# A change to a kernel

A Trainium2 kernel in raw Bass. Each change is traced through the code before it is run; then its result is given, and at the end why.

## The inputs

From the reference program:

~~~python
kernel_name = 'mk_adaln_d1_jaxref_r8_7e6d00'
_drawn_inputs = setup_inputs
def setup_inputs(seed: int=0):
    np.random.seed(seed)
    _w = jnp.asarray
    def _L0_attn_setup():
        import jax, jax.numpy as jnp
        import numpy as np
        B, S, D = (8, 256, 128)
        EPS = 1e-07
        def _loc_weights(steps):
            idx = jnp.arange(steps)
            location = jnp.abs(idx[None, :] - idx[:, None]).astype(jnp.float32)
            lw = 1.0 / (location + EPS) * (location != 0).astype(jnp.float32)
            return lw
        key = jax.random.key(seed)
        kx, kw = jax.random.split(key)
        x = jax.random.normal(kx, (B, S, D), dtype=jnp.float32)
        limit = float(np.sqrt(6.0 / (D + D)))
        W = jax.random.uniform(kw, (D, D), dtype=jnp.float32, minval=-limit, maxval=limit)
        b = jnp.zeros((D,), dtype=jnp.float32)
        return {'x': x, 'W': W, 'b': b}
    _L0_attn_in = _L0_attn_setup()
    def _L0_ffn_setup():
        import jax, jax.numpy as jnp
        import numpy as np
        D_MODEL, D_FF, N_EXPERTS, TOP_K = (128, 512, 8, 2)
        BATCH, SEQ = (2, 256)
        key = jax.random.key(seed)
        ks = jax.random.split(key, 10)
        s = 0.02
        return {'x': jax.random.normal(ks[0], (BATCH, SEQ, D_MODEL), jnp.float32), 'Wg': jax.random.normal(ks[1], (D_MODEL, N_EXPERTS), jnp.float32) * s, 'W1': jax.random.normal(ks[2], (N_EXPERTS, D_MODEL, D_FF), jnp.float32) * s, 'b1': jnp.zeros((N_EXPERTS, D_FF), jnp.float32), 'W2': jax.random.normal(ks[3], (N_EXPERTS, D_FF, D_MODEL), jnp.float32) * s, 'b2': jnp.zeros((N_EXPERTS, D_MODEL), jnp.float32), 'Ws1': jax.random.normal(ks[4], (D_MODEL, D_FF), jnp.float32) * s, 'bs1': jnp.zeros((D_FF,), jnp.float32), 'Ws2': jax.random.normal(ks[5], (D_FF, D_MODEL), jnp.float32) * s, 'bs2': jnp.zeros((D_MODEL,), jnp.float32)}
    _L0_ffn_in = _L0_ffn_setup()
    _L0_c = _w((lambda *s: np.random.randn(*s).astype(np.float32) * 0.05)(8, 128))
    _L0_wmod = _w((lambda *s: np.random.randn(*s).astype(np.float32) * 0.05)(128, 6 * 128) * 128 ** (-0.5))
    _d = {'L0_attn_x': _L0_attn_in['x'], 'L0_attn_W': _L0_attn_in['W'], 'L0_attn_b': _L0_attn_in['b'], 'L0_ffn_Wg': _L0_ffn_in['Wg'], 'L0_ffn_W1': _L0_ffn_in['W1'], 'L0_ffn_b1': _L0_ffn_in['b1'], 'L0_ffn_W2': _L0_ffn_in['W2'], 'L0_ffn_b2': _L0_ffn_in['b2'], 'L0_ffn_Ws1': _L0_ffn_in['Ws1'], 'L0_ffn_bs1': _L0_ffn_in['bs1'], 'L0_ffn_Ws2': _L0_ffn_in['Ws2'], 'L0_ffn_bs2': _L0_ffn_in['bs2'], 'L0_c': _L0_c, 'L0_wmod': _L0_wmod}
    _x0 = _d['L0_attn_x']
    _d['L0_attn_x'] = jax.random.normal(jax.random.fold_in(jax.random.key(seed), 1), (8, 1024, 128), dtype=_x0.dtype)
    del _x0
    return _d
def setup_inputs(seed=0):
    import zlib
    import numpy as np
    out = dict(_drawn_inputs(seed))
    spreads = {'L0_attn_b': (0.0, 0.8),
     'L0_ffn_b1': (0.0, 0.8),
     'L0_ffn_b2': (0.0, 0.462),
     'L0_ffn_bs1': (0.0, 0.8),
     'L0_ffn_bs2': (0.0, 0.336)}
    factors = {'L0_attn_W': 8.0,
     'L0_ffn_Wg': 2.872,
     'L0_ffn_W1': 5.207,
     'L0_ffn_W2': 4.073,
     'L0_ffn_Ws1': 3.706,
     'L0_ffn_Ws2': 2.849}
    for name, (base, spread) in spreads.items():
        noise = np.random.default_rng([zlib.crc32(name.encode()), seed]).standard_normal(out[name].shape)
        drawn = base * np.exp(spread * noise) if base else spread * noise
        out[name] = jnp.asarray(drawn.astype(out[name].dtype))
    for name, factor in factors.items():
        out[name] = (out[name] * factor).astype(out[name].dtype)
    return out
~~~

## The kernel

This version passes the check below. Parts that the changes do not touch are left out, as marked.

~~~python
from contextlib import ExitStack
import numpy as np
import concourse.bass as bass
from concourse import mybir
F32 = mybir.dt.float32
F32R = mybir.dt.float32r
I32 = mybir.dt.int32
U32 = mybir.dt.uint32
ALU = mybir.AluOpType
ACT = mybir.ActivationFunctionType
AX = mybir.AxisListType
P = 128
B, S, D = 8, 1024, 128
G = S // P
T = B * S
E, F = 8, 512
C = F // P
HALVES = 2
PART = C // HALVES
TILE = 512
SMALL = 256
K = TILE // P
REGION = T + SMALL
ROW = D + 2
LARGE_TILES = 24
SMALL_TILES = (2 * T - LARGE_TILES * TILE) // SMALL + E - 1
ROW_TILES = LARGE_TILES + SMALL_TILES
SPARE = E * REGION
X_ROWS = SPARE + SMALL
Z_ROWS = 2 * T
NOWHERE = 2 * Z_ROWS
W2_AT, B1_AT, B2_AT = F, F + C * D, F + C * D + C
PACK = B2_AT + D
# ... lines 34 to 37 left out
FRONT = 8
RING = 3
CYCLE = 2 * RING
CYCLES = (ROW_TILES + 1) // CYCLE
# ... lines 42 to 46 left out
def sent_before(i, pos):
    n = 16 * (TILE + SMALL) // P * i
    return n if pos < RING else n + 16 * rows_of(pos - RING) // P
# ... lines 50 to 57 left out
        self.eng, self.sem, self.start, self.n = eng, sem, start, 0
    def __call__(self, ins, wait=True):
# ... lines 60 to 65 left out
def adaln_moe(nc, x, c_t, wmod, w_att, b_att, wg, packs, out):
    with ExitStack() as ctx:
# ... lines 68 to 71 left out
        def sem(name):
            return ctx.enter_context(nc.semaphore(name))
        rows_x = nc.dram_tensor("rows_x", [X_ROWS, ROW], F32).ap()
        rows_z = nc.dram_tensor("rows_z", [Z_ROWS, D], F32).ap()
        mod_rows = nc.dram_tensor("mod_rows", [B, 5, D], F32).ap()
        ident = sb("ident", [P, P])
        before = sb("before", [P, P])
# ... lines 79 to 91 left out
        w_shared = sb("w_shared", [P, PACK])
        w_ring = sb("w_ring", [P, RING * PACK])
        wmod_sb = w_ring[:, 0:MOD]
        mod = sb("mod", [P, B, 5, D])
        mod_col = sb("mod_col", [D, 4, B])
        res = sb("res", [P, B * G, D])
# ... lines 98 to 107 left out
        rows_all = sb("rows_all", [P, NORMAL + S + ROWS + NORMAL])
        last_xhat = rows_all[:, 0:S].rearrange("p (g d) -> p g d", g=G)
        xhat2 = rows_all[:, NORMAL:NORMAL + S].rearrange("p (g d) -> p g d", g=G)
        row_2 = rows_all[:, NORMAL + S:NORMAL + S + ROWS].rearrange("p (g r) -> p g r", g=G)
        others = rows_all[:, NORMAL + S + ROWS:NORMAL + S + ROWS + NORMAL].rearrange("p (g d) -> p g d", g=G)
        w_exp = [w_ring[:, i * PACK:(i + 1) * PACK] for i in range(RING)]
        w_exp += [rows_all[:, i * PACK:(i + 1) * PACK] for i in range(CYCLE - RING)]
        normal = [a.rearrange("p (g d) -> p g d", g=G) for a in
                  (w_ring[:, PACK:PACK + NORMAL], w_ring[:, PACK + NORMAL:PACK + 2 * NORMAL], rows_all[:, 0:NORMAL])]
        work = sb("work", [P, 4 * S + 2 * G * ROW])
        prob = work[:, 0:4 * S].rearrange("p (t s) -> p t s", t=4)
        mod_8 = work[0:B, 4 * S:4 * S + MOD].rearrange("p (m d) -> p m d", d=D)
        half_sign = work[0:B, 4 * S + MOD:4 * S + MOD + 2 * D].rearrange("p (m d) -> p m d", d=D)
        h_hi, h_lo, q_hi, q_lo = ([sb(f"{n}{i}", [D, S], F32R) for i in range(2)] for n in ("h_hi", "h_lo", "q_hi", "q_lo"))
# ... lines 122 to 126 left out
        last_1 = work[:, 4 * S:4 * S + G * ROW].rearrange("p (g r) -> p g r", g=G)
        last_2 = work[:, 4 * S + G * ROW:4 * S + 2 * G * ROW].rearrange("p (g r) -> p g r", g=G)
# ... lines 129 to 136 left out
        earlier = prefix[2][:, G // 2 - 1:G // 2 + G, :]
# ... lines 138 to 140 left out
        slot = [sb(f"slot{i}", [P, 2, G], I32) for i in range(2)]
# ... lines 142 to 148 left out
        count_i = sb("count_i", [P, E], I32)
        tiles_i = sb("tiles_i", [P, E], I32)
# ... lines 151 to 156 left out
        table_e = sb("table_e", [P, LARGE_TILES, 2], I32)
        table_r = sb("table_r", [P, LARGE_TILES, 2], I32)
        pad_at = sb("pad_at", [P, E], I32)
        small_at = RING * K * ROW
# ... lines 161 to 165 left out
        for i in range(RING):
            tile_x.append(lw[:, i * K * ROW:(i + 1) * K * ROW].rearrange("p (k r) -> p k r", r=ROW))
            tile_x.append(small_rows[i].rearrange("p (k r) -> p k r", r=ROW))
        tags = [sb(f"tags{i}", [P, rows_of(i) // P, 2]) for i in range(CYCLE)]
        xt_hi, xt_lo = ([h_hi[par][:, i * TILE:(i + 1) * TILE] for par in range(2)] for i in range(2))
        w1_hi, w1_lo = ([h_lo[par][:, i * F:(i + 1) * F] for par in range(2)] for i in range(2))
        hidden = [work[:, i * C * TILE:(i + 1) * C * TILE].rearrange("p (c n) -> p c n", c=C) for i in range(RING)]
        tile_y = [sb(f"tile_y{i}", [P, K, D]) for i in range(RING)]
        h_f = [tile_y[i][:, :, :].rearrange("p k d -> p (k d)") for i in range(2)]
        score = ps("score", [P, 4, 512])
        value = ps("value", [P, 3, 512])
        misc = ps("misc", [P, 512])
        yacc = [value[:, 0, :], value[:, 1, :], misc[:, :]]
        xt_ps = value[:, 2, :]
# ... lines 180 to 256 left out
        table_ready = sem("table_ready")
        padded = sem("padded")
        x_loaded = [sem(f"x_loaded{i}") for i in range(CYCLE)]
        w_loaded = [sem(f"w_loaded{i}") for i in range(CYCLE)]
        xt_ps_ready = sem("xt_ps_ready")
        x_hi_ready = sem("x_hi_ready")
        x_split = sem("x_split")
        w_hi_ready = sem("w_hi_ready")
        w_split = sem("w_split")
        tagged = sem("tagged")
        up_ready = sem("up_ready")
        hidden_ready = sem("hidden_ready")
        down_ready = sem("down_ready")
# ... lines 270 to 275 stand in the diff
        bias_step = sem("bias_step")
        fin_ready = sem("fin_ready")
        stored = sem("stored")
        x_v = x.rearrange("(b p g) d -> p b (g d)", b=B, p=P, g=G)
        out_v = out.rearrange("(b p g) d -> b p (g d)", b=B, p=P, g=G)
        z_v = rows_z.rearrange("(k b p g) d -> b p k (g d)", k=2, b=B, p=P, g=G)
        ROUTE, CHOOSE = 20, 8
        z_at = [h2_t[:, 0:2 * S], h2_t[:, 2 * S:4 * S], work[:, 4 * S:6 * S],
                rows_all[:, 0:2 * S], rows_all[:, 2 * S:4 * S], w_ring[:, 0:2 * S]]
        z_order = [b for i in range(B // 2) for b in (B // 2 + i, i)]
        z_slot = {b: z_at[i % len(z_at)] for i, b in enumerate(z_order)}
        fin_parts = [p for i in range(B // 2 - 1) for p in ((B // 2 + i, 0), (i, None), (B // 2 + i, 1))]
        fin_parts += [(B // 2 - 1, None), (B - 1, 0), (B - 1, 1)]
        block = ctx.enter_context(nc.Block())
        def wait(eng, on, count):
            if not isinstance(count, int) or count > 0:
                eng.wait_ge(on, count)
# ... lines 293 to 297 left out
        def wait_alone(eng, *waits):
            for on, v in waits:
                wait(eng, on, v)
# ... lines 301 to 303 left out
        def _(sp):
            for b in range(B):
                if b == 1:
                    sp.wait_ge(cond_loaded, 32)
                sp.dma_start(res[:, b * G:(b + 1) * G, :].rearrange("p g d -> p (g d)"), x_v[:, b, :]).then_inc(x_in[min(b, 2)], 16)
            sp.dma_start(w_shared[:, :], packs[E]).then_inc(shared_loaded, 16)
            def load_weights(j, pos):
                e = sp.value_load(table_e[0:1, :, :].rearrange("p m o -> p (m o)")[:, bass.ds(j, 1)], min_val=0, max_val=E - 1)
                sp.dma_start(w_exp[pos][:, :], packs[bass.ds(e, 1), :, :].rearrange("e p n -> (e p) n")).then_inc(w_loaded[pos], 16)
            def load_rows(j, pos):
                n = rows_of(pos)
                r = sp.value_load(table_r[0:1, :, :].rearrange("p m o -> p (m o)")[:, bass.ds(j, 1)], min_val=0, max_val=X_ROWS - n)
                sp.dma_start(tile_x[pos][:, :, :].rearrange("p k r -> p (k r)"),
                             rows_x[bass.ds(r, n), :].rearrange("(p k) r -> p (k r)", p=P)).then_inc(x_loaded[pos], 16)
            sp.wait_ge(const_ready, 1)
            sp.dma_start(rows_x[SPARE:X_ROWS, :].rearrange("(p k) r -> p (k r)", p=P),
                         pad_rows[:, :, :].rearrange("p k r -> p (k r)")).then_inc(padded, 16)
            sp.wait_ge(mod_ready, 1)
            for to, at in ((slice(0, 2), slice(0, 2)), (slice(2, 5), slice(3, 6))):
                sp.dma_start(mod_rows[:, to, :], mod_8[:, at, :]).then_inc(mod_stored, 16)
            sp.wait_ge(mod_stored, 32)
            sp.dma_start(mod[:, :, :, :].rearrange("p b m d -> p (b m d)"),
                         mod_rows.rearrange("(o b) m d -> o (b m d)", o=1).to_broadcast([P, B * 5 * D])).then_inc(mod_loaded, 16)
            sp.wait_ge(counted, 1)
            for e in range(E):
                at = sp.value_load(pad_at[0:1, e:e + 1], min_val=0, max_val=SPARE - SMALL)
                sp.dma_start(rows_x[bass.ds(at, SMALL), :].rearrange("(p k) r -> p (k r)", p=P),
                             pad_rows[:, :, :].rearrange("p k r -> p (k r)")).then_inc(padded, 16)
            sp.wait_ge(table_ready, 1)
            for pos in range(RING):
                load_weights(pos, pos)
            sp.wait_ge(padded, 16 * (E + 1))
            for par in range(2):
                sp.wait_ge(scattered[par], 16 * 2 * G * B // 2)
            for pos in range(RING):
                load_rows(pos, pos)
            for pos in range(RING, CYCLE):
                load_weights(pos, pos)
                load_rows(pos, pos)
            def load(i, pos):
                j = CYCLE * i + pos
                wait_alone(sp, (xt_ps_ready, j - CYCLE + 1), (tagged, j - CYCLE + 1))
                load_rows(j, pos)
                wait_alone(sp, (y_evac, FRONT + j - CYCLE + 1))
                load_weights(j, pos)
            with sp.Fori(1, CYCLES - 1) as i:
                for pos in range(CYCLE):
                    load(i, pos)
            for pos in range(CYCLE - 1):
# ... lines 353 to 367 stand in the diff
                if i == 2:
                    for b in z_order[len(z_at):]:
                        load_results(b)
            sp.wait_ge(stored, 16 * len(fin_parts))
        @block.gpsimd
        def _(pool):
            def rstd_1(b0, b1):
                pool.wait_ge(ln1_moments, b1)
                rs = rstd[:, b0 * G:b1 * G]
                nc.gpsimd.tensor_scalar(rs, moments[:, b0 * G:b1 * G, 1], EPS_LN, None, ALU.add).then_inc(ln1_pool_step, b1 - b0)
                pool.wait_ge(ln1_pool_step, b1)
                nc.gpsimd.tensor_tensor(rs, rs, minus_half[:, 0:(b1 - b0) * G], ALU.pow).then_inc(ln1_rstd, b1 - b0)
            step = Chain(pool, const_step, 0)
# ... lines 381 to 407 left out
            step(nc.gpsimd.iota(pad_rows[:, :, D:D + 1].bitcast(I32), pattern=[[0, SMALL // P]], base=NOWHERE, channel_multiplier=0))
            nc.gpsimd.tensor_copy(carry[0:1, :], region_at[0:1, :]).then_inc(const_ready, 1)
            def modulation():
# ... lines 411 to 415 left out
                step(nc.gpsimd.tensor_tensor(gates, gates, half_sign, ALU.mult))
                step(nc.gpsimd.tensor_scalar(gates, gates, 0.125, 4.0, ALU.max, ALU.mult))
                step(nc.gpsimd.tensor_tensor(gates, gates, half_sign, ALU.mult))
                attention = mod_8[:, 0:2, :]
                nc.gpsimd.tensor_tensor(attention, attention, mod_8[:, 2:3, :].to_broadcast([B, 2, D]), ALU.mult).then_inc(mod_ready, 1)
            def add_shift(b):
# ... lines 422 to 425 left out
                r = res[:, b * G:b * G + G, :]
                nc.gpsimd.tensor_tensor(r, r, mod[:, b:b + 1, 0, :].to_broadcast([P, G, D]), ALU.add).then_inc(shift_added, 1)
# ... lines 428 to 432 left out
            def scale_rows(b):
# ... lines 434 to 436 left out
                scale = mod[:, b:b + 1, 3, :].to_broadcast([P, G, D])
                nc.gpsimd.tensor_tensor(rows_1[b % 2][:, :, 0:D], xhat2[:, :, :], scale, ALU.mult).then_inc(ln2_mod_step, 1)
            def shift_rows(b):
                pool.wait_ge(ln2_mod_step, b + 1)
                shift_ = mod[:, b:b + 1, 2, :].to_broadcast([P, G, D])
                to = rows_1[b % 2][:, :, 0:D]
                nc.gpsimd.tensor_tensor(to, to, shift_, ALU.add).then_inc(ln2_h, 1)
            def scatter(b, m):
                k, g = m // G, m % G
                nc.gpsimd.indirect_dma_start(rows_x[:, :], bass.IndirectOffsetOnAxis(ap=slot[b % 2][:, k, g:g + 1], axis=0),
# ... lines 447 to 597 left out
            pool.wait_ge(hidden_ready, 5)
# ... lines 599 to 608 left out
            pool.wait_ge(hidden_ready, 9)
# ... lines 610 to 613 left out
            pool.wait_ge(hidden_ready, 12)
# ... lines 615 to 621 left out
            def send(i, pos, paced=True):
                par, n = pos % RING, FRONT + CYCLE * i + pos
                if rows_of(pos) == TILE:
                    steps = [None, (up_ready, HALVES * (n + 3)), (down_ready, n + 2), (up_ready, HALVES * (n + 4))]
                else:
                    steps = [None, (down_ready, n + 2)]
                wait_alone(pool, (y_ready, CYCLE * i + pos + 1))
                for k in range(rows_of(pos) // P):
                    if paced and steps[k]:
                        on, count = steps[k]
                        wait_alone(pool, (on, count))
                    nc.gpsimd.indirect_dma_start(rows_z[:, :], bass.IndirectOffsetOnAxis(ap=tags[pos][:, k, 0:1].bitcast(I32), axis=0),
                                                 tile_y[par][:, k, :], None, bounds_check=Z_ROWS - 1, oob_is_err=False).then_inc(y_sent[par], 16)
# ... lines 635 to 642 stand in the diff
            act.dma_start(wmod_sb[:, :], wmod).then_inc(cond_loaded, 16)
            act.dma_start(watt_sb[:, :], w_att).then_inc(small_loaded, 16)
            act.dma_start(batt_sb[:, :], b_att).then_inc(small_loaded, 16)
            act.dma_start(wg_sb[:, :], wg).then_inc(small_loaded, 16)
            def modulation():
                act.wait_ge(mod_ps_ready, 1)
                nc.scalar.activation(mod_8[:, :, :].rearrange("b (h m) d -> b h (m d)", h=2), value[0:B, 0:2, 0:MOD // 2], ACT.Copy).then_inc(mod_evac, 1)
            def normalise(b, g0=0, g1=G):
                if g0 == 0:
                    act.wait_ge(ln1_ready, b + 1)
                    wait(act, value_used, b - 2)
                for g in range(g0, g1):
                    at = b * G + g
                    ins = nc.scalar.activation(normal[b % 3][:, g, 0:D], res[:, at, :], ACT.Identity,
                                               scale=rstd[:, at:at + 1], bias=shift[:, at:at + 1])
# ... lines 658 to 661 left out
            def transposed(b, par, half, bank=misc[:, :]):
                wait_alone(act, (ht_ps_ready, 2 * b + half + 1))
                at = slice(half * 512, half * 512 + 512)
                nc.scalar.activation(h_f[half], bank, ACT.Identity,
                                     scale=mod_col[:, 2, bass.ds(b, 1)], bias=mod_col[:, 0, bass.ds(b, 1)]).then_inc(ht_ready, 1)
                act.wait_ge(ht_ready, 2 * b + half + 1)
                nc.scalar.activation(h_hi[par][:, at], h_f[half], ACT.Copy).then_inc(h_hi_ready, 1)
            def queries(b, par, half, bank=misc[:, :]):
                act.wait_ge(qt_ps_ready, 2 * b + half + 1)
                nc.scalar.activation(q_hi[par][:, half * 512:half * 512 + 512], bank, ACT.Identity,
                                     bias=batt_sb[:, 0:1]).then_inc(q_hi_ready, 1)
# ... lines 673 to 680 left out
            def stage_h2t(b, half, bank=misc[:, :]):
                act.wait_ge(h2t_ps_ready, 2 * b + half + 1)
                nc.scalar.activation(h2_t[:, b * S + half * 512:b * S + half * 512 + 512], bank, ACT.Identity,
                                     scale=mod_col[:, 3, b:b + 1], bias=mod_col[:, 1, b:b + 1]).then_inc(h2t_staged, 1)
# ... lines 685 to 780 left out
            def split_x(n, par, src):
                wait(act, up_ready, HALVES * (n - 1))
# ... lines 783 to 786 left out
            def relu(n, w, par, rows=TILE):
                for c in range(C):
                    if c % PART == 0:
                        act.wait_ge(up_ready, HALVES * n + c // PART + 1)
                    ins = nc.scalar.activation(hidden[par][:, c, 0:rows], score[:, c, 0:rows], ACT.Relu,
                                               bias=w[:, B1_AT + c:B1_AT + c + 1])
                    if c % PART == PART - 1:
                        ins.then_inc(hidden_ready, 1)
            def shared_rows(n):
                return h2_t[:, n * TILE:(n + 1) * TILE]
# ... lines 797 to 808 left out
            stage_h2t(B - 1, 1, xt_ps)
# ... lines 810 to 822 left out
            def expert_w(i, pos):
                act.wait_ge(w_loaded[pos], loads(i))
                act.wait_ge(up_ready, HALVES * (FRONT + CYCLE * i + pos - 1))
                split_w((pos + 1) % 2, w_exp[pos])
            def expert_x(i, pos):
                act.wait_ge(xt_ps_ready, CYCLE * i + pos + 1)
                split_x(FRONT + CYCLE * i + pos, pos % 2, xt_ps[:, 0:rows_of(pos)])
            def expert_relu(i, pos):
                relu(FRONT + CYCLE * i + pos, w_exp[pos], pos % RING, rows_of(pos))
# ... lines 832 to 842 left out
            with act.Fori(0, CYCLES - 1) as i:
                for pos in range(CYCLE):
                    expert(i, pos)
            for pos in range(CYCLE - 4):
                expert(CYCLES - 1, pos)
            def last_x(i):
                n = FRONT + ROW_TILES + i
                act.wait_ge(up_ready, HALVES * (n - 1))
                split_x(n, n % 2, shared_rows(FRONT + i))
            expert_relu(CYCLES - 1, CYCLE - 3)
            act.wait_ge(up_ready, HALVES * (FRONT + ROW_TILES - 1))
            split_w((1 + ROW_TILES) % 2, w_shared)
            last_x(0)
            expert_relu(CYCLES - 1, CYCLE - 2)
            last_x(1)
            for i in range(SHARED_TILES - FRONT):
                relu(FRONT + ROW_TILES + i, w_shared, i % 2)
# ... lines 860 to 862 left out
        def _(dve):
# ... lines 864 to 876 left out
            def shift_1(b0, b1):
                dve.wait_ge(ln1_rstd, b1)
                nc.vector.scalar_tensor_tensor(out=shift[:, b0 * G:b1 * G], in0=moments[:, b0 * G:b1 * G, 0], scalar=-1.0,
                                               in1=rstd[:, b0 * G:b1 * G], op0=ALU.mult, op1=ALU.mult).then_inc(ln1_ready, b1 - b0)
# ... lines 881 to 883 left out
            def location_weights(i):
                at = slice(2 * P * i, 2 * P * i + 2 * P)
                nc.vector.reciprocal(lw_from[:, at], lw_from[:, at]).then_inc(lw_ready, 1)
            def silu_rest():
# ... lines 888 to 891 left out
                nc.vector.tensor_tensor(silu[:, :], silu[:, :], c_sb[:, :], ALU.mult).then_inc(silu_ready, 1)
# ... lines 893 to 901 left out
            def mirror(i):
                dve.wait_ge(mirror_ps_ready, i + 1)
                at = slice((G // 2 - 1) * P, (G - 1) * P) if i == 0 else slice(0, (G // 2 - 1) * P)
                nc.vector.tensor_copy(lw[:, at], misc[:, 0:at.stop - at.start]).then_inc(mirrored, 1)
            def split_h(b, par, half):
                at = slice(half * 512, half * 512 + 512)
                dve.wait_ge(h_hi_ready, 2 * b + half + 1)
                nc.vector.tensor_tensor(h_lo[par][:, at], h_f[half], h_hi[par][:, at].bitcast(F32), ALU.subtract).then_inc(h_split, 1)
            def split_q(b, par, half, bank=misc[:, :]):
                at = slice(half * 512, half * 512 + 512)
# ... lines 912 to 945 left out
            def weigh(b, t):
# ... lines 947 to 953 left out
                at = (G - 1 - t) * P
                nc.vector.tensor_tensor(prob[:, t % 4, :].rearrange("p (h n) -> p h n", h=2), score[:, 2 * (t % 2):2 * (t % 2) + 2, :],
                                        lw[:, at:at + S].rearrange("p (h n) -> p h n", h=2), ALU.mult).then_inc(score_used, 1)
# ... lines 957 to 994 left out
            def count_chosen(b, step):
                dve.wait_ge(route_step, step.now())
                step(nc.vector.tensor_copy(top_f[:, :, :], top_i[:, :, :]))
                step(nc.vector.tensor_tensor(hot_1[:, :, :], expert_no[:, :, :], top_f[:, :, 0:1].to_broadcast([P, G, E]), ALU.is_equal), wait=False)
# ... lines 999 to 1014 left out
            def assign(b):
# ... lines 1016 to 1019 left out
                step(nc.vector.tensor_tensor(hot_1[:, :, :], hot_1[:, :, :], place[:, :, :], ALU.mult), wait=False)
# ... lines 1021 to 1031 left out
                step(nc.vector.tensor_copy(first_rows[:, :, D].bitcast(I32), token_no[:, :]), wait=False)
                step(nc.vector.tensor_scalar(other_rows[:, :, D].bitcast(I32), token_no[:, :], float(T), None, ALU.add))
                nc.vector.tensor_scalar(token_no[:, :], token_no[:, :], float(S), None, ALU.add).then_inc(slots_ready, 1)
# ... lines 1035 to 1043 left out
            def rows_for_experts(b):
# ... lines 1045 to 1050 left out
                nc.vector.tensor_tensor(to, xhat2[:, :, :], scale, ALU.mult).then_inc(ln2_mod_step, 1)
# ... lines 1052 to 1149 left out
            def shared_rows(n):
                return h2_t[:, n * TILE:(n + 1) * TILE]
            def rows_before_last():
# ... lines 1153 to 1158 left out
                scale = mod[:, b:b + 1, 3, :].to_broadcast([P, G, D])
                shift_ = mod[:, b:b + 1, 2, :].to_broadcast([P, G, D])
                step(nc.vector.tensor_tensor(to, xhat2[:, :, :], scale, ALU.mult))
                dve.wait_ge(ln2_h, b)
                nc.vector.tensor_tensor(to, to, shift_, ALU.add).then_inc(ln2_h, 1)
            def last_rows():
# ... lines 1165 to 1169 left out
                scale = mod[:, B - 1:B, 3, :].to_broadcast([P, G, D])
                shift_ = mod[:, B - 1:B, 2, :].to_broadcast([P, G, D])
                dve.wait_ge(ln2_h, B - 1)
                step(nc.vector.tensor_tensor(last_xhat[:, :, :], last_xhat[:, :, :], scale, ALU.mult))
# ... lines 1174 to 1176 left out
            def shared(n):
                par, half = n % 2, n % 2
                dve.wait_ge(down_ready, n + 1)
                step = Chain(dve, y_step, 2 * n)
                bias = w_shared[:, B2_AT:PACK].rearrange("p (o d) -> p o d", o=1).to_broadcast([P, K, D])
                step(nc.vector.tensor_tensor(tile_y[par][:, :, :], yacc[par].rearrange("p (k d) -> p k d", k=K), bias, ALU.add))
                gate = mod[:, n // 2:n // 2 + 1, 4, :].to_broadcast([P, K, D])
                step(nc.vector.tensor_tensor(tile_y[par][:, :, :], tile_y[par][:, :, :], gate, ALU.mult))
                r = res[:, (n // 2) * G + K * half:(n // 2) * G + K * half + K, :]
                nc.vector.tensor_tensor(r, r, tile_y[par][:, :, :], ALU.add).then_inc(y_evac, 1)
# ... lines 1187 to 1197 left out
            def fill_table(kind, ends, size, limit):
                tables(nc.vector.scalar_tensor_tensor(out=row_at[:, 0:E], in0=ends[:, before_], scalar=-float(size), in1=row_at[:, 0:E],
                                                    op0=ALU.mult, op1=ALU.add))
                tables(nc.vector.tensor_tensor(row_step[:, :], row_at[:, 1:E + 1], row_at[:, 0:E], ALU.subtract))
                ends_b = ends[:, own].rearrange("p (o e) -> p o e", o=1).to_broadcast([P, LARGE_TILES, E])
                step_b = row_step[:, :].rearrange("p (o e) -> p o e", o=1).to_broadcast([P, LARGE_TILES, E])
                tables(nc.vector.tensor_tensor(past[:, :, :], tile_no[:, :, :], ends_b, ALU.is_ge))
                tables(nc.vector.tensor_reduce(tile_e[:, :], past[:, :, :], AX.X, ALU.add), wait=False)
                tables(nc.vector.tensor_scalar(tile_r[:, :], tile_no[:, :, 0], float(size), row_at[:, 0:1], ALU.mult, ALU.add))
                tables(nc.vector.tensor_scalar(table_e[:, :, kind], tile_e[:, :], float(E - 1), None, ALU.min), wait=False)
                tables(nc.vector.tensor_tensor(past[:, :, :], past[:, :, :], step_b, ALU.mult))
# ... lines 1209 to 1215 left out
            def large_tiles():
                ends = tiles_up_to(0, count, TILE, 0)
# ... lines 1218 to 1220 left out
                tables(fill_table(0, ends, TILE, SPARE))
                tables(nc.vector.tensor_tensor(rest[:, :], ends[:, own], ends[:, before_], ALU.subtract))
                tables(nc.vector.scalar_tensor_tensor(out=row_at[:, 0:E], in0=rest[:, :], scalar=float(TILE), in1=region_at[:, :],
                                                      op0=ALU.mult, op1=ALU.add), wait=False)
                tables(nc.vector.scalar_tensor_tensor(out=rest[:, :], in0=rest[:, :], scalar=-float(TILE), in1=count[:, :],
                                                      op0=ALU.mult, op1=ALU.add))
# ... lines 1227 to 1263 left out
            def add_bias(b):
                part = past[:, 0:D // E, :].rearrange("p m (o e) -> p o (m e)", o=1)
                step = Chain(dve, bias_step, 2 * (b - FRONT // 2))
                bias = w_shared[:, B2_AT:PACK].rearrange("p (o d) -> p o d", o=1)
                step(nc.vector.tensor_tensor(part, mod[:, b:b + 1, 4, :], bias, ALU.mult))
                r = res[:, b * G:(b + 1) * G, :]
                step(nc.vector.tensor_tensor(r, r, part.to_broadcast([P, G, D]), ALU.add))
            def expert_split(i, pos):
                j = CYCLE * i + pos
                split_w(1 + j, (pos + 1) % 2, w_exp[pos])
                split_x(FRONT + j, pos % 2, xt_ps[:, 0:rows_of(pos)])
            def expert_tags(i, pos):
                nc.vector.tensor_copy(tags[pos][:, :, :], tile_x[pos][:, :, D:ROW]).then_inc(tagged, 1)
            def evacuate_expert(i, pos):
                j, par, groups = CYCLE * i + pos, pos % RING, rows_of(pos) // P
                wait(dve, y_sent[par], sent_before(i, pos))
                dve.wait_ge(down_ready, FRONT + j + 1)
                bias = w_exp[pos][:, B2_AT:PACK].rearrange("p (o d) -> p o d", o=1).to_broadcast([P, groups, D])
                nc.vector.tensor_tensor(tile_y[par][:, 0:groups, :], yacc[par][:, 0:groups * D].rearrange("p (k d) -> p k d", k=groups),
                                        bias, ALU.add).then_inc(y_evac, 1)
            def weigh_expert(i, pos):
                j, par, groups = CYCLE * i + pos, pos % RING, rows_of(pos) // P
                dve.wait_ge(tagged, j + 1)
                dve.wait_ge(y_evac, FRONT + j + 1)
                for k in range(groups):
                    ins = nc.vector.tensor_scalar(tile_y[par][:, k, :], tile_y[par][:, k, :], tags[pos][:, k, 1:2], None, ALU.mult)
                ins.then_inc(y_ready, 1)
            def expert(i, pos):
                expert_split(*ahead(i, pos, 3))
                evacuate_expert(i, pos)
                expert_tags(*ahead(i, pos, 3))
                weigh_expert(i, pos)
            expert_split(0, 0)
            expert_tags(0, 0)
            shared(FRONT - 1)
            expert_split(0, 1)
            expert_tags(0, 1)
            expert_split(0, 2)
            expert_tags(0, 2)
            for pos in range(CYCLE):
                expert(0, pos)
                if 0 < pos <= B - FRONT // 2:
                    add_bias(FRONT // 2 - 1 + pos)
            with dve.Fori(1, CYCLES - 1) as i:
                for pos in range(CYCLE):
                    expert(i, pos)
            for pos in range(CYCLE - 4):
                expert(CYCLES - 1, pos)
            def last_x(i):
# ... lines 1313 to 1321 stand in the diff
                r = res[:, b * G + K * half:b * G + K * half + K, :]
                nc.vector.tensor_tensor(z0, yacc[(i + 2) % RING].rearrange("p (k d) -> p k d", k=K), z0, ALU.add).then_inc(y_evac, 1)
                dve.wait_ge(y_evac, FRONT + ROW_TILES + i + 1)
                fin(nc.vector.tensor_tensor(z0, z0, z1, ALU.add))
                fin(nc.vector.tensor_tensor(z0, z0, gate, ALU.mult))
                nc.vector.tensor_tensor(r, r, z0, ALU.add).then_inc(fin_ready, 1)
            def add_front(b):
                dve.wait_ge(z_loaded[b], 16)
                z0, z1 = (z_slot[b][:, k * S:(k + 1) * S].rearrange("p (g d) -> p g d", d=D) for k in range(2))
                gate = mod[:, b:b + 1, 4, :].to_broadcast([P, G, D])
                r = res[:, b * G:b * G + G, :]
                fin(nc.vector.tensor_tensor(z0, z0, z1, ALU.add))
                fin(nc.vector.tensor_tensor(z0, z0, gate, ALU.mult))
                nc.vector.tensor_tensor(r, r, z0, ALU.add).then_inc(fin_ready, 1)
            last = CYCLE - 4
            split_w(1 + ROW_TILES, (1 + ROW_TILES) % 2, w_shared)
            last_x(0)
# ... lines 1339 to 1347 stand in the diff
                gate = mod[:, b:b + 1, 4, :].to_broadcast([P, K, D])
                r = res[:, b * G + K * half:b * G + K * half + K, :]
                fin(nc.vector.tensor_tensor(z0, z0, z1, ALU.add))
                fin(nc.vector.tensor_tensor(z0, z0, gate, ALU.mult))
                fin(nc.vector.tensor_tensor(r, r, z0, ALU.add), wait=False)
                dve.wait_ge(down_ready, FRONT + ROW_TILES + i + 1)
                nc.vector.tensor_tensor(z1, yacc[(i + 2) % RING].rearrange("p (k d) -> p k d", k=K), gate, ALU.mult).then_inc(y_evac, 1)
                dve.wait_ge(y_evac, FRONT + ROW_TILES + i + 1)
                dve.wait_ge(fin_step, fin.now())
# ... lines 1357 to 1364 stand in the diff
            add_shared(2)
            last_x(6)
            add_front(1)
            last_x(7)
            add_shared(3)
            add_shared(4)
            add_front(2)
            add_shared(5)
            add_front(3)
            add_shared(6)
            add_last_shared(7)
        @block.tensor
        def _(pe):
            def columns():
                pe.wait_ge(cond_loaded, 32)
                pe.wait_ge(silu_ready, 1)
                for i, m in enumerate((0, 3, 1, 4)):
                    ins = nc.tensor.matmul(misc[:, i * B:(i + 1) * B], wmod_sb[:, m * D:(m + 1) * D], silu[:, :], start=True, stop=True)
                ins.then_inc(col_ps_ready, 1)
            def misc_rows(src, half, bank=misc):
                for k in range(4):
                    ins = nc.tensor.transpose(bank[:, k * P:(k + 1) * P], src[:, 4 * half + k, 0:D], ident[:, :])
                return ins
            def transpose_h(b, half, bank=misc):
# ... lines 1389 to 1392 left out
                if half and bank is misc:
# ... lines 1394 to 1396 left out
                misc_rows(normal[b % 3], half, bank).then_inc(ht_ps_ready, 1)
# ... lines 1398 to 1402 left out
            def queries(b, par, half, bank=misc):
                pe.wait_ge(h_split, 2 * b + 1 + half)
                if bank is misc:
                    pe.wait_ge(ht_ready if not half else qt_ready, 2 * b + 2 - half)
                at = slice(half * 512, half * 512 + 512)
                product(bank[:, :], (watt_hi[:, :], watt_lo[:, :]), (h_hi[par][:, at], h_lo[par][:, at])).then_inc(qt_ps_ready, 1)
            def scores(b, par, t):
# ... lines 1410 to 1413 left out
                for half in range(2):
                    at = slice(half * 512, half * 512 + 512)
                    ins = product(score[:, 2 * (t % 2) + half, :], (h_hi[par][:, keys], h_lo[par][:, keys]), (q_hi[par][:, at], q_lo[par][:, at]))
                ins.then_inc(score_ready, 1)
            def values(b, par, t):
# ... lines 1419 to 1421 left out
                for s in range(G):
                    c0 = (s % 3) * (D + 1)
                    ins = nc.tensor.matmul(value[:, s // 3, c0:c0 + D + 1], prob[:, t % 4, s * P:(s + 1) * P], normal[b % 3][:, t, :],
                                           start=(t == 0 and s % 3 == 0), stop=(t == G - 1), skip_group_check=True)
                ins.then_inc(value_step, 1)
            def transpose_h2(b, half, bank=misc, rows=xhat2):
                pe.wait_ge(ln2_xhat, b + 1)
                if half and bank is misc:
                    pe.wait_ge(h2t_staged, 2 * b + 1)
                misc_rows(rows, half, bank).then_inc(h2t_ps_ready, 1)
            def gate_logits(b):
                pe.wait_ge(h2t_staged, 2 * b + 2)
                for g in range(G):
                    ins = nc.tensor.matmul(misc[:, g * E:(g + 1) * E], h2_t[:, b * S + g * P:b * S + (g + 1) * P], wg_sb[:, :], start=True, stop=True)
# ... lines 1436 to 1570 left out
            def up(n, m, x_par, w_par, rows=TILE, first=False):
                pe.wait_ge(w_split, m + 1)
                pe.wait_ge(x_split, n + 1)
                for c in range(C):
                    if not first and c % PART == 0:
                        pe.wait_ge(hidden_ready, HALVES * (n - 1) + c // PART + 1)
                    at = slice(c * P, (c + 1) * P)
                    ins = product(score[:, c, 0:rows], (w1_hi[w_par][:, at], w1_lo[w_par][:, at]),
# ... lines 1579 to 1581 left out
            def down(n, w, par, rows=TILE, first=False, part=None, banks=2):
                part = par if part is None else part
                if not first:
                    pe.wait_ge(y_evac, n + 1 - banks)
                for c in range(C):
                    if c % PART == 0:
                        pe.wait_ge(hidden_ready, HALVES * n + c // PART + 1)
                    for k in range(rows // P):
                        ins = nc.tensor.matmul(yacc[par][:, k * D:(k + 1) * D], hidden[part][:, c, k * P:(k + 1) * P],
                                               w[:, W2_AT + c * D:W2_AT + (c + 1) * D],
                                               start=(c == 0 and k == 0), stop=(c == C - 1), skip_group_check=True)
                ins.then_inc(down_ready, 1)
# ... lines 1594 to 1600 left out
            pe.wait_ge(h2t_staged, FRONT)
# ... lines 1602 to 1613 left out
            transpose_h2(B - 1, 1, xt_ps, last_xhat)
# ... lines 1615 to 1629 left out
            def transpose_rows(i, pos, first=False):
                pe.wait_ge(x_loaded[pos], loads(i))
                if not first:
                    pe.wait_ge(x_split, FRONT + CYCLE * i + pos)
                for k in range(rows_of(pos) // P):
                    ins = nc.tensor.transpose(xt_ps[:, k * P:(k + 1) * P], tile_x[pos][:, k, 0:D], ident[:, :])
                ins.then_inc(xt_ps_ready, 1)
            def expert_up(i, pos):
                j = CYCLE * i + pos
                up(FRONT + j, 1 + j, pos % 2, (pos + 1) % 2, rows_of(pos))
            def expert_down(i, pos):
                down(FRONT + CYCLE * i + pos, w_exp[pos], pos % RING, rows_of(pos))
            def expert(i, pos):
                expert_up(*ahead(i, pos, 1))
                transpose_rows(*ahead(i, pos, 3))
                expert_down(i, pos)
            transpose_rows(0, 0, True)
            shared_down(FRONT - 1)
            transpose_rows(0, 1)
            expert_up(0, 0)
            transpose_rows(0, 2)
            with pe.Fori(0, CYCLES - 1) as i:
                for pos in range(CYCLE):
                    expert(i, pos)
            for pos in range(CYCLE - 4):
                expert(CYCLES - 1, pos)
# ... lines 1656 to 1661 stand in the diff
            def last_down(i):
# ... lines 1663 to 1669 stand in the diff
                last_down(i)
def kernel(**inputs):
    from concourse import bacc
    from concourse.bass_utils import run_bass_kernel_spmd
    a = {k.removeprefix("L0_"): np.asarray(v) for k, v in inputs.items()}
    def chunks(w):
        return w.reshape(C, P, D).transpose(1, 0, 2).reshape(P, C * D)
    def pack(w1, b1, w2, b2):
        return np.concatenate([w1, chunks(w2), b1.reshape(C, P).T, np.broadcast_to(b2, (P, D))], axis=1)
    packs = [pack(a["ffn_W1"][e], a["ffn_b1"][e], a["ffn_W2"][e], a["ffn_b2"][e]) for e in range(E)]
    packs.append(pack(a["ffn_Ws1"], a["ffn_bs1"], a["ffn_Ws2"], a["ffn_bs2"]))
    arrays = {
# ... lines 1682 to 1690 left out
    return r.results[0]["out"].reshape(B, S, D)
~~~

## The check

Each version is built for the chip and then run in the instruction-level simulator with its race detector on. The run must end, and the outputs must be finite and agree with the reference within bounds. A version can fail by a data race, a semaphore race, a deadlock, NaN or inf, wrong values, a read of memory that it has not written, or a refusal by the build. The simulator fills memory that was never written with NaN and refuses most reads of bytes that still belong to an earlier tile. The race detector takes semaphore waits and drains, with what follows from them, as order. Queue order serves between TensorE's matmuls and transposes, except in the row-tile case below; on another engine it does not order a compute instruction's write after an earlier compute instruction's read, whatever the distance. It also counts as data races, when nothing orders them, two engines on one PSUM bank and 32-partition quadrant, reads included; two matmuls from different row tiles of one tiling mode into one bank and quadrant; and two Pool instructions in which different Q7 cores both read or both write the same 16 partitions, the cores being counted from each operand's start partition. A wait on an engine's compute instruction covers its earlier compute instructions. Most reads of SBUF or PSUM bytes last written under another tensor's name are refused, padding included.

## Change 1, to the kernel above

~~~diff
--- before.py
+++ after.py
@@ -270,6 +270,9 @@
         y_evac = sem("y_evac")
         y_step = sem("y_step")
         y_ready = sem("y_ready")
+        quarter_ready = sem("quarter_ready")
+        quarter_evac = sem("quarter_evac")
+        quarter_scaled = sem("quarter_scaled")
         y_sent = [sem(f"y_sent{i}") for i in range(RING)]
         z_loaded = [sem(f"z_loaded{i}") for i in range(B)]
         fin_step = sem("fin_step")
@@ -353,15 +356,18 @@
                 load(CYCLES - 1, pos)
             for par in range(RING):
                 sp.wait_ge(y_sent[par], sent_in_all(par))
-            def load_results(b):
-                sp.dma_start(z_slot[b].rearrange("p (k n) -> p k n", k=2), z_v[b]).then_inc(z_loaded[b], 16)
+            def load_results(b, n0=0, n1=S):
+                sp.dma_start(z_slot[b].rearrange("p (k n) -> p k n", k=2)[:, :, n0:n1], z_v[b][:, :, n0:n1]).then_inc(z_loaded[b], 16)
             def store(i):
                 b, half = fin_parts[i]
                 sp.wait_ge(fin_ready, i + 1)
                 at = slice(0, G) if half is None else slice(half * K, half * K + K)
                 sp.dma_start(out_v[b, :, at.start * D:at.stop * D],
                              res[:, b * G + at.start:b * G + at.stop, :].rearrange("p g d -> p (g d)")).then_inc(stored, 16)
-            for b in z_order[:len(z_at)]:
+            load_results(z_order[0], 0, TILE)
+            load_results(z_order[1])
+            load_results(z_order[0], TILE, S)
+            for b in z_order[2:len(z_at)]:
                 load_results(b)
             for i in range(len(fin_parts)):
                 store(i)
@@ -635,8 +641,16 @@
             with pool.Fori(0, CYCLES - 1) as i:
                 for pos in range(CYCLE):
                     send(i, pos)
-            for pos in range(CYCLE - 1):
-                send(CYCLES - 1, pos, paced=(pos < CYCLE - 3))
+            for pos in range(CYCLE - 2):
+                send(CYCLES - 1, pos, paced=(pos < CYCLE - 4))
+            par = (CYCLE - 2) % RING
+            for k in range(TILE // P):
+                if k < TILE // P - 1:
+                    pool.wait_ge(quarter_scaled, k + 1)
+                else:
+                    pool.wait_ge(y_ready, ROW_TILES)
+                nc.gpsimd.indirect_dma_start(rows_z[:, :], bass.IndirectOffsetOnAxis(ap=tags[CYCLE - 2][:, k, 0:1].bitcast(I32), axis=0),
+                                             tile_y[par][:, k, :], None, bounds_check=Z_ROWS - 1, oob_is_err=False).then_inc(y_sent[par], 16)
         @block.scalar
         def _(act):
             act.dma_start(c_sb[:, :], c_t).then_inc(cond_loaded, 16)
@@ -1313,9 +1327,49 @@
                 n = FRONT + ROW_TILES + i
                 split_x(n, n % 2, shared_rows(FRONT + i))
             fin = Chain(dve, fin_step, 0)
+            def last_expert():
+                pos, j = CYCLE - 2, ROW_TILES - 1
+                par = pos % RING
+                bias = w_exp[pos][:, B2_AT:PACK]
+                dve.wait_ge(y_sent[par], sent_before(CYCLES - 1, pos))
+                dve.wait_ge(tagged, j + 1)
+                for k in range(K):
+                    if k < K - 1:
+                        dve.wait_ge(quarter_ready, k + 1)
+                    else:
+                        dve.wait_ge(down_ready, FRONT + j + 1)
+                    evac = nc.vector.tensor_tensor(tile_y[par][:, k, :], yacc[par][:, k * D:(k + 1) * D], bias, ALU.add)
+                    if k < K - 1:
+                        evac.then_inc(quarter_evac, 1)
+                        dve.wait_ge(quarter_evac, k + 1)
+                    else:
+                        evac.then_inc(y_evac, 1)
+                        dve.wait_ge(y_evac, FRONT + j + 1)
+                    scaled = nc.vector.tensor_scalar(tile_y[par][:, k, :], tile_y[par][:, k, :], tags[pos][:, k, 1:2], None, ALU.mult)
+                    if k < K - 1:
+                        scaled.then_inc(quarter_scaled, 1)
+                    else:
+                        scaled.then_inc(y_ready, 1)
+            def shared_into_result(i):
+                b, half = divmod(FRONT + i, 2)
+                y = w_ring[:, RING * PACK - TILE:RING * PACK].rearrange("p (k d) -> p k d", k=K)
+                r = res[:, b * G + K * half:b * G + K * half + K, :]
+                dve.wait_ge(down_ready, FRONT + ROW_TILES + i + 1)
+                nc.vector.tensor_tensor(y, yacc[(i + 2) % RING].rearrange("p (k d) -> p k d", k=K),
+                                        mod[:, b:b + 1, 4, :].to_broadcast([P, K, D]), ALU.mult).then_inc(y_evac, 1)
+                dve.wait_ge(y_evac, FRONT + ROW_TILES + i + 1)
+                fin(nc.vector.tensor_tensor(r, r, y, ALU.add), wait=False)
+            def rows_into_result(i):
+                b, half = divmod(FRONT + i, 2)
+                z0, z1 = (z_slot[b][:, k * S + half * TILE:k * S + half * TILE + TILE].rearrange("p (g d) -> p g d", d=D) for k in range(2))
+                r = res[:, b * G + K * half:b * G + K * half + K, :]
+                dve.wait_ge(z_loaded[b], 16)
+                fin(nc.vector.tensor_tensor(z0, z0, z1, ALU.add))
+                fin(nc.vector.tensor_tensor(z0, z0, mod[:, b:b + 1, 4, :].to_broadcast([P, K, D]), ALU.mult))
+                nc.vector.tensor_tensor(r, r, z0, ALU.add).then_inc(fin_ready, 1)
             def add_shared(i):
                 b, half = divmod(FRONT + i, 2)
-                dve.wait_ge(z_loaded[b], 16)
+                dve.wait_ge(z_loaded[b], 32 if b == z_order[0] else 16)
                 dve.wait_ge(down_ready, FRONT + ROW_TILES + i + 1)
                 z0, z1 = (z_slot[b][:, k * S + half * TILE:k * S + half * TILE + TILE].rearrange("p (g d) -> p g d", d=D) for k in range(2))
                 gate = mod[:, b:b + 1, 4, :].to_broadcast([P, K, D])
@@ -1339,9 +1393,9 @@
             evacuate_expert(CYCLES - 1, last)
             weigh_expert(CYCLES - 1, last)
             last_x(1)
-            for pos in range(last + 1, CYCLE - 1):
-                evacuate_expert(CYCLES - 1, pos)
-                weigh_expert(CYCLES - 1, pos)
+            evacuate_expert(CYCLES - 1, last + 1)
+            weigh_expert(CYCLES - 1, last + 1)
+            last_expert()
             def add_last_shared(i):
                 b, half = divmod(FRONT + i, 2)
                 z0, z1 = (z_slot[b][:, k * S + half * TILE:k * S + half * TILE + TILE].rearrange("p (g d) -> p g d", d=D) for k in range(2))
@@ -1357,8 +1411,9 @@
                 nc.vector.tensor_tensor(r, r, z1, ALU.add).then_inc(fin_ready, 1)
             last_x(2)
             last_x(3)
+            shared_into_result(0)
             last_x(4)
-            add_shared(0)
+            rows_into_result(0)
             add_front(0)
             last_x(5)
             add_shared(1)
@@ -1656,6 +1711,17 @@
             for pos in range(CYCLE - 4, CYCLE - 2):
                 expert_up(CYCLES - 1, pos + 1)
                 expert_down(CYCLES - 1, pos)
+            def last_expert_down():
+                n, pos = FRONT + ROW_TILES - 1, CYCLE - 2
+                par = pos % RING
+                pe.wait_ge(y_evac, n - 1)
+                pe.wait_ge(hidden_ready, HALVES * (n + 1))
+                for k in range(K):
+                    for c in range(C):
+                        ins = nc.tensor.matmul(yacc[par][:, k * D:(k + 1) * D], hidden[par][:, c, k * P:(k + 1) * P],
+                                               w_exp[pos][:, W2_AT + c * D:W2_AT + (c + 1) * D],
+                                               start=(c == 0 and k == 0), stop=(c == C - 1), skip_group_check=True)
+                    ins.then_inc(quarter_ready if k < K - 1 else down_ready, 1)
             def last_up(i):
                 n = FRONT + ROW_TILES + i
                 up(n, 1 + ROW_TILES, n % 2, (1 + ROW_TILES) % 2)
@@ -1663,7 +1729,7 @@
                 down(FRONT + ROW_TILES + i, w_shared, (i + 2) % RING, part=i % 2, banks=3)
             pe.wait_ge(h2t_staged, 2 * B)
             last_up(0)
-            expert_down(CYCLES - 1, CYCLE - 2)
+            last_expert_down()
             for i in range(SHARED_TILES - FRONT):
                 if i + 1 < SHARED_TILES - FRONT:
                     last_up(i + 1)
~~~

### Trace

1. The hunks in order.
 - Semaphores: adds `quarter_ready`, `quarter_evac`, `quarter_scaled`.
 - SP: `load_results` takes a column range. Batch `z_order[0]` is loaded in two DMAs, with the load of `z_order[1]` between them.
 - Pool: the generic sends stop at pos 3. Pos 4 is sent by quarters on `quarter_scaled` 1, 2, 3 and then `y_ready`. Pacing ends at pos 1.
 - DVE helpers: `last_expert`, `shared_into_result`, `rows_into_result`. The `add_shared` wait becomes 32 for `z_order[0]`.
 - DVE tail: `last_expert()` replaces the evacuate/weigh pair of pos 4. `add_shared(0)` is split around `last_x(4)`, with scratch `y` at the end of `w_ring`.
 - PE: `last_expert_down` runs k outside c, with an increment per quarter. It replaces `expert_down(CYCLES - 1, CYCLE - 2)`.

2. Constants. T = 8192, so SMALL_TILES = (16384 - 12288)/256 + 7 = 23 and ROW_TILES = 47. CYCLE = 6 and CYCLES = 48/6 = 8. The last tile is j = 46 = 6·7 + 4, pos 4. The `tile_x` list alternates large and small, so pos 4 has 512 rows and K = 4 quarters. par = 4 % 3 = 1, and `yacc[1]` is `value[:, 1, :]`, one 2 KiB bank.

3. PE waits of `last_expert_down`. n = 8 + 46 = 54. The old call waited `y_evac` ≥ n + 1 - 2 = 53, and the new one waits n - 1 = 53. The old `hidden_ready` waits were 109 and 110; the new single wait is 110. ACT issues `expert_relu(CYCLES - 1, CYCLE - 2)` before `last_x(1)`, so the count is reached. No cycle arises here.

4. Do the accumulation bits survive the reordered loop? At k = 0, c = 0 `start` clears the whole bank. Quarter 0 accumulates over c = 0..3. Quarter 1 at c = 0 has `start` false and its columns have clear bits, so it overwrites, then accumulates. Quarters 2 and 3 do the same. The values are right.

5. Can DVE read a quarter while PE writes the next one? PE runs `for k`, and `ins.then_inc(quarter_ready if k < K - 1 else down_ready, 1)`.
 - k = 0: four matmuls into `value[:, 1, 0:128]`, then `quarter_ready` = 1. PE has no wait before k = 1 and goes on into `value[:, 1, 128:256]`.
 - DVE: `dve.wait_ge(quarter_ready, 1)`, then `tensor_tensor(tile_y[1][:, 0, :], yacc[1][:, 0:128], bias, ALU.add)`. It reads the same bank on all 128 partitions, hence all four quadrants.
 - k = 1: `quarter_ready` = 2 releases the read of columns 128..255, while PE writes columns 256..383.
 - k = 2: `quarter_ready` = 3 releases the read of columns 256..383, while PE writes columns 384..511.
 - k = 3: `down_ready` ≥ 55 comes after all of tile 46's matmuls, so this last read is clear.

6. Does any line order those matmuls against those reads? `quarter_evac` is waited on only by DVE, and `quarter_scaled` only by Pool. PE's only `y_evac` wait stands before the k loop. For quarter 0 the DVE read follows the k = 0 matmuls but has no edge to k = 1, 2 or 3. The disjoint columns do not help: the Trainium skill's PSUM page says a different address in the same bank and quadrant still collides, with a TensorE write against a VectorE read among the measured pairs. The check counts such a pair as a data race. This holds on every schedule, since the edge is missing in the program.

7. Did the old code avoid this? There `down` incremented `down_ready` only after the last matmul, and `evacuate_expert` waited for it before touching the bank. PE's next products meanwhile went to other banks (`score`, another `yacc`). That whole-bank wait is what the quarters remove.

8. SP loads. `z_order[0]` = 4. Two DMAs each add 16 to `z_loaded[4]`, and SP does not wait between them. `rows_into_result(0)` has b = 4, half = 0 and waits `z_loaded[4]` ≥ 16. Can engine completions of the second DMA fill that count? The DMA page of the Trainium skill says two DMAs in flight on one semaphore can satisfy such a wait before the first has landed, and that DMAs complete in no FIFO order. Nothing closes this, so the wait can be met by different increments, and the z0/z1 reads may precede the first DMA's data. This is a second fault, later in the run: these loads follow all `y_sent` waits, including tile 46's sends. `add_shared(1)`, also b = 4, waits 32 and is sound.

9. DVE `last_expert`: `y_sent[1]` ≥ 16·6·7 + 16·2 = 704, which is cycles 0..6 plus pos 1 of the last cycle, so `tile_y[1]` is free. `tagged` ≥ 47 covers the tags. Each in-place scale waits for its evacuation. `y_evac` reaches 55 and `y_ready` reaches 47, as before.

10. Pool quarters: `quarter_scaled` 1..3 and `y_ready` ≥ 47 each follow the scale of the quarter sent. Four sends of 16 go to `y_sent[1]`, the same total as before, so SP's final wait is met. Dropping the pacing removes only waits that do not protect `tile_y`.

11. Scratch `y`: PACK = 512 + 512 + 4 + 128 = 1156, so `y` covers `w_ring` columns 2956..3467, inside `w_exp[2]`. Its last user is tile 44. PE's reads lie before `down_ready` 56, and DVE's bias read was completed by its `y_evac` wait. `z_slot` takes columns 0..2047 of `w_ring`, so there is no overlap.

12. PE's later banks. `last_down(2)` writes `yacc[1]` with n = 57 and banks 3, waiting `y_evac` ≥ 55, the final evacuation of tile 46. That reuse is ordered. The `down` call is visible.

13. Weighing. The bank conflict between `last_expert_down` at k = 1..3 and the first three evacuations is unordered on every schedule, and comes before the result loads. The shared `z_loaded[4]` would be a semaphore race afterwards. The forecast is a data race on PSUM bank `value[:, 1, :]`.

Verdict before the run: it fails with a data race (chance of passing: 3 in 100).

### Result

The version failed with a data race.

~~~text
PsumBankConflict: PSUM bank conflict (core 0): DVE READ(value) and the earlier PE WRITE(value) both use PSUM bank 5, partitions 0-31, and nothing orders them: the earlier instruction is PE instruction #2674 and engine DVE is only synchronized with PE instructions through #2664.
Prior Instruction I-6671 :  PE Matmult out=[dt.float32@value_set+896:[[1536, 128], [1, 128]]] in=[dt.float32@rows_all_set+1796:[[4128, 128], [1, 128]], dt.float32@work_set+2944:[[6176, 128], [1, 128]]] start_tensor_calc=False stop_tensor_calc=False tile_size=(128, 128) tile_position=(0, 0) 
Current Instruction I-4316 : DVE TensorTensor wait:S[quarter_ready]>=1 out=[dt.float32@tile_y1_set:[[512, 128], [1, 128]]] in=[dt.float32@value_set+512:[[1536, 128], [1, 128]], dt.float32@rows_all_set+2184:[[4128, 128], [1, 128]]] op=AluOpType.add  update:S[quarter_evac]++1
~~~

## Trying a fix

Steps 5 and 6 found it: `quarter_ready` ≥ 1 releases the read at `value_set+512`, while the PE write at `value_set+896`, quarter 3, uses the same bank 5. Two alternating banks with `quarter_evac` waits keep the quarters. Step 8's shared `z_loaded[4]` is mended too, with a semaphore for the second half.

~~~diff
--- before.py
+++ after.py
@@ -275,5 +275,5 @@
         quarter_scaled = sem("quarter_scaled")
         y_sent = [sem(f"y_sent{i}") for i in range(RING)]
-        z_loaded = [sem(f"z_loaded{i}") for i in range(B)]
+        z_loaded = [sem(f"z_loaded{i}") for i in range(B + 1)]
         fin_step = sem("fin_step")
         bias_step = sem("bias_step")
@@ -358,5 +358,5 @@
                 sp.wait_ge(y_sent[par], sent_in_all(par))
             def load_results(b, n0=0, n1=S):
-                sp.dma_start(z_slot[b].rearrange("p (k n) -> p k n", k=2)[:, :, n0:n1], z_v[b][:, :, n0:n1]).then_inc(z_loaded[b], 16)
+                sp.dma_start(z_slot[b].rearrange("p (k n) -> p k n", k=2)[:, :, n0:n1], z_v[b][:, :, n0:n1]).then_inc(z_loaded[b if n0 == 0 else B], 16)
             def store(i):
                 b, half = fin_parts[i]
@@ -1339,5 +1339,6 @@
                     else:
                         dve.wait_ge(down_ready, FRONT + j + 1)
-                    evac = nc.vector.tensor_tensor(tile_y[par][:, k, :], yacc[par][:, k * D:(k + 1) * D], bias, ALU.add)
+                    bank = (yacc[par], xt_ps)[k % 2]
+                    evac = nc.vector.tensor_tensor(tile_y[par][:, k, :], bank[:, k * D:(k + 1) * D], bias, ALU.add)
                     if k < K - 1:
                         evac.then_inc(quarter_evac, 1)
@@ -1370,5 +1371,5 @@
             def add_shared(i):
                 b, half = divmod(FRONT + i, 2)
-                dve.wait_ge(z_loaded[b], 32 if b == z_order[0] else 16)
+                dve.wait_ge(z_loaded[B if b == z_order[0] else b], 16)
                 dve.wait_ge(down_ready, FRONT + ROW_TILES + i + 1)
                 z0, z1 = (z_slot[b][:, k * S + half * TILE:k * S + half * TILE + TILE].rearrange("p (g d) -> p g d", d=D) for k in range(2))
@@ -1718,8 +1719,11 @@
                 pe.wait_ge(hidden_ready, HALVES * (n + 1))
                 for k in range(K):
+                    bank = (yacc[par], xt_ps)[k % 2]
+                    if k >= 2:
+                        pe.wait_ge(quarter_evac, k - 1)
                     for c in range(C):
-                        ins = nc.tensor.matmul(yacc[par][:, k * D:(k + 1) * D], hidden[par][:, c, k * P:(k + 1) * P],
+                        ins = nc.tensor.matmul(bank[:, k * D:(k + 1) * D], hidden[par][:, c, k * P:(k + 1) * P],
                                                w_exp[pos][:, W2_AT + c * D:W2_AT + (c + 1) * D],
-                                               start=(c == 0 and k == 0), stop=(c == C - 1), skip_group_check=True)
+                                               start=(c == 0 and k < 2), stop=(c == C - 1), skip_group_check=True)
                     ins.then_inc(quarter_ready if k < K - 1 else down_ready, 1)
             def last_up(i):
~~~

Each read now meets PE only in the other bank, and PE returns to a bank after its evacuation. `up` for tile 46 waited `x_split` ≥ 55, so `xt_ps` is likely free; the split's left-out lines carry that. DVE reaches the evacuations without later PE work, so the new waits should close no cycle. Starting at k = 0 and 1 clears both banks. The remaining risks are the extra semaphore and an order in the scratch `y` that the first fault hid. Chance of passing: 87 in 100.

The patched version passed the check.

The run confirms the whole patch under the race detector, in the simulator and not on a chip, but no hunk alone. It cures the bank conflict and keeps all four quarters. It gives up PE's free run: k = 2 and k = 3 wait for the evacuations of quarters 0 and 1. The forecast guessed at left-out lines for `xt_ps`. Its "only in the other bank" is false for the reads of quarters 2 and 3: after its k = 3 matmuls PE has no wait for them and may go on in `score` and `misc`. Those are still other banks than the ones read.

## Why change 1 failed

The deciding rule, in the check and the Trainium skill's PSUM page, is that two engines on one bank and quadrant need order even at different columns. Before the change, DVE read the bank only after `down_ready`, which follows the last matmul of the tile.

A chip is exposed too: the page reports `PSUM_COLLISION` and wrong read data for overlapping TensorE writes and VectorE reads. That overlap was not run on a chip here.

The trace in hindsight. Steps 5 and 6 decided it, and the result confirms them.

The second fault of step 8, two DMAs in flight counted on `z_loaded[4]` with a wait at 16, was not reached by the failing run, and no run tested it alone. The DMA page supports it. The patched version does not have it: the first half alone counts on `z_loaded[4]`, the second half counts on `z_loaded[B]`, and `add_shared(1)` waits for that at 16. Its wait need not name the first half again, since `rows_into_result(0)` waited for that half earlier and `add_shared(1)` reads only the second. Step 12 relied on the printed `down` call.

To carry over. When an evacuation is split so that a reader starts before the producer finishes, check that the matmuls still to come write another PSUM bank or other quadrants, or wait until the reader is done with this one, since disjoint columns of one bank and quadrant do not separate PE from DVE. When a load is split in two, check that a wait for the first part has a semaphore that the second DMA does not increment, that the second DMA is issued only after that wait or after the first DMA has completed, or that the wait counts both DMAs in full.
